# A change to a kernel

A Trainium2 kernel in raw Bass. Each change is traced through the code before it is run; then its result is given, and at the end why.

## The inputs

From the reference program:

~~~python
kernel_name = 'mk_xattn_ffn_d4_seqx_r8_9af2fc'
~~~

The reference program's inputs, by name, type and shape:

~~~text
x: float32 [16, 256, 128]
ctx_512: float32 [16, 1601, 64]
L0_xattn_Wk: float32 [128, 128]
L0_xattn_bk: float32 [128]
L0_xattn_Wq: float32 [128, 128]
L0_xattn_bq: float32 [128]
L0_xattn_Wv: float32 [128, 128]
L0_xattn_bv: float32 [128]
L0_xattn_Wck: float32 [64, 128]
L0_xattn_bck: float32 [128]
L0_xattn_Wcq: float32 [128, 128]
L0_xattn_bcq: float32 [128]
L0_xattn_Wcv: float32 [64, 128]
L0_xattn_bcv: float32 [128]
L0_xattn_Wp: float32 [128, 128]
L0_xattn_bp: float32 [128]
L0_ffn_hasher_w: float32 [32, 128]
L0_ffn_keys: float32 [32, 32]
L0_ffn_values_down: float32 [32, 128, 32]
L0_ffn_values_up: float32 [32, 32, 128]
L0_ffn_scale: float32 [1]
L1_xattn_Wq: float32 [128, 128]
L1_xattn_Wkv: float32 [256, 64]
L1_xattn_Wo: float32 [128, 128]
L1_ffn_w1: float32 [512, 128]
L1_ffn_conv_w: float32 [512, 1, 3]
L1_ffn_conv_b: float32 [512]
L1_ffn_w2: float32 [128, 512]
L2_xattn_ln1_g: float32 [128]
L2_xattn_ln1_b: float32 [128]
L2_xattn_ln2_g: float32 [128]
L2_xattn_ln2_b: float32 [128]
L2_xattn_a1_wq: float32 [16, 128, 32]
L2_xattn_a1_wk: float32 [16, 128, 32]
L2_xattn_a1_wv: float32 [16, 128, 32]
L2_xattn_a1_li1_w: float32 [512, 128]
L2_xattn_a1_li1_b: float32 [128]
L2_xattn_a1_lnx_g: float32 [128]
L2_xattn_a1_lnx_b: float32 [128]
L2_xattn_a1_lny_g: float32 [128]
L2_xattn_a1_lny_b: float32 [128]
L2_xattn_a1_ln3_g: float32 [128]
L2_xattn_a1_ln3_b: float32 [128]
L2_xattn_a1_li2_w: float32 [128, 512]
L2_xattn_a1_li2_b: float32 [512]
L2_xattn_a1_li3_w: float32 [512, 128]
L2_xattn_a1_li3_b: float32 [128]
L2_xattn_a2_wq: float32 [16, 128, 32]
L2_xattn_a2_wk: float32 [16, 64, 32]
L2_xattn_a2_wv: float32 [16, 64, 32]
L2_xattn_a2_li1_w: float32 [512, 128]
L2_xattn_a2_li1_b: float32 [128]
L2_xattn_a2_lnx_g: float32 [128]
L2_xattn_a2_lnx_b: float32 [128]
L2_xattn_a2_lny_g: float32 [64]
L2_xattn_a2_lny_b: float32 [64]
L2_xattn_a2_ln3_g: float32 [128]
L2_xattn_a2_ln3_b: float32 [128]
L2_xattn_a2_li2_w: float32 [128, 512]
L2_xattn_a2_li2_b: float32 [512]
L2_xattn_a2_li3_w: float32 [512, 128]
L2_xattn_a2_li3_b: float32 [128]
L2_ffn_Wg: float32 [8, 128]
L2_ffn_ln_scale: float32 [8, 128]
L2_ffn_ln_bias: float32 [8, 128]
L2_ffn_W1: float32 [8, 128, 32]
L2_ffn_b1: float32 [8, 32]
L2_ffn_W2: float32 [8, 32, 128]
L2_ffn_b2: float32 [8, 128]
L3_xattn_Wq: float32 [128, 128]
L3_xattn_bq: float32 [128]
L3_xattn_Wk: float32 [64, 128]
L3_xattn_bk: float32 [128]
L3_xattn_Wv: float32 [64, 128]
L3_xattn_bv: float32 [128]
L3_xattn_Wo: float32 [128, 128]
L3_xattn_bo: float32 [128]
L3_ffn_Wg: float32 [16, 128]
L3_ffn_We_gate: float32 [16, 64, 128]
L3_ffn_We_up: float32 [16, 64, 128]
L3_ffn_We_down: float32 [16, 128, 64]
L3_ffn_Ws_gate: float32 [256, 128]
L3_ffn_Ws_up: float32 [256, 128]
L3_ffn_Ws_down: float32 [128, 256]
L3_ffn_Wsg: float32 [1, 128]
~~~

## The kernel

This version passes the check below. Parts that the changes do not touch are left out, as marked.

~~~python
from contextlib import ExitStack
import concourse.bass as bass
from concourse import mybir
F32 = mybir.dt.float32
BF16 = mybir.dt.bfloat16
U32 = mybir.dt.uint32
ALU = mybir.AluOpType
ACT = mybir.ActivationFunctionType
AX = mybir.AxisListType
P = 128
BATCH, TOK, C, CC, NKEY = 16, 256, 128, 64, 1601
HEADS = 16
QUADS = HEADS // 4
QT = TOK // P
# ... lines 15 to 29 left out
class Sems:
    def __init__(self, nc, ctx, stage, names):
        self.work = {n: ctx.enter_context(nc.semaphore(f"{stage}_{n}")) for n in names + ["iter_done"]}
        self.go = {e: ctx.enter_context(nc.semaphore(f"{stage}_go_{e}")) for e in ("pe", "act", "dve", "pool")}
    def __getitem__(self, name):
        return self.work[name]
    def end_iteration(self, eng, who):
        eng.drain().then_inc(self["iter_done"], 1)
        eng.wait_ge(self.go[who], 1)
        eng.sem_clear(self.go[who])
    def next_iteration(self, sp):
        sp.wait_ge(self["iter_done"], 4)
        nums = sorted(s.num for s in self.work.values())
        if nums[-1] - nums[0] + 1 == len(nums):
            sp.sem_clear(range(nums[0], nums[-1] + 1))
        else:
            for s in self.work.values():
                sp.sem_clear(s)
        for s in self.go.values():
            sp.sem_inc(s, 1)
class Chain:
    def __init__(self, eng, sem):
        self.eng, self.sem, self.n = eng, sem, 0
# ... lines 53 to 56 left out
class Mem:
    def __init__(self, nc, ctx, stage):
        self.nc, self.ctx, self.stage = nc, ctx, stage
    def __call__(self, name, shape, dt=F32):
        return self.ctx.enter_context(self.nc.sbuf_tensor(f"{self.stage}_{name}", shape, dt))
def load_weights(nc, ctx, stage, pairs, prepare=None):
# ... lines 63 to 76 left out
def ln_stats(dve, S, L, tiles, rows=None):
    for t, x in enumerate(tiles):
        ins = dve.bn_stats(L.st[0:x.shape[0], t, :], x)
    L.chain(ins)
    for t, x in enumerate(tiles):
        ins = dve.bn_aggr(L.mv[0:x.shape[0], t, :], L.st[0:x.shape[0], t, :])
# ... lines 83 to 88 left out
def ln_rstd(pool, S, L, k, nt):
    pool.wait_ge(S["ln_var"], k + 1)
    pool.tensor_scalar(L.ve[:, 0:nt, :], L.mv[:, 0:nt, 1:2], EPS, None, ALU.add).then_inc(S["ln_eps"], 1)
    pool.wait_ge(S["ln_eps"], k + 1)
    pool.tensor_tensor(L.rs[:, 0:nt, :], L.ve[:, 0:nt, :], L.mh[:, 0:nt, :], ALU.pow).then_inc(S["ln_rstd"], 1)
# ... lines 94 to 106 left out
        self.chain, self.count = chain, 0
# ... lines 108 to 110 left out
        self.tiles, self.chunks = key_tiles(nk), key_chunks(nk)
# ... lines 112 to 119 left out
        self.S4, self.bank, self.ident = G.S4, G.bank, G.ident
        self.scale = scale
        self.probs = sb("probs", [P, bufs, 4 * TOK])
        self.unit_max = sb("unit_max", [P, QT, 4, 4])
        self.negmax = sb("negmax", [P, QT, 4])
        self.negmax_row = sb("negmax_row", [4, 2, TOK], BF16)
PIECES = 4
class Ev:
    def __init__(self, kind, s=None, g=0, t=0, i=0, k=0, nxt=False, job=None, src=0, j=0, c=0, part=0, quad=0, r=0):
        self.kind, self.s, self.g, self.t, self.i, self.k, self.nxt = kind, s, g, t, i, k, nxt
        self.job, self.src, self.j, self.c, self.part, self.quad, self.r = job, src, j, c, part, quad, r
# ... lines 131 to 135 left out
    with_tail, with_core, with_next = cur >= 1, 0 <= cur < BATCH, cur + 1 < BATCH
    cross, own = sources[0], sources[1:]
    steps = [(s, g, t) for s in sources for g in range(QUADS) for t in range(s.T)]
# ... lines 139 to 151 left out
    for s, g, nxt, start, stop in windows:
# ... lines 153 to 192 left out
    plan = [Ev("begin")]
# ... lines 194 to 204 left out
        e.cur = cur
        e.batch = cur - 1 if e.kind in ("pv", "quad_out") and e.nxt else cur + 1 if e.nxt else cur
# ... lines 207 to 209 left out
    plan = [e for cur in range(-1, BATCH + 1) for e in segment8(sources, cur)]
# ... lines 211 to 228 left out
        if e.kind in SIDE8:
# ... lines 230 to 270 left out
def attention8(nc, G, stage, x_in, x_out, w, with_self):
# ... lines 272 to 277 left out
    W = KW + ns * TOK
# ... lines 279 to 282 left out
    with ExitStack() as ctx:
# ... lines 284 to 286 left out
        x_sb = [sb(f"x{p}", [P, QT, C]) for p in range(2)]
        ctxT = [sb(f"ctxT{p}", [CC, NKEY]) for p in range(2)]
        x_res, res = sb("x_res", [P, QT, C]), sb("res", [P, QT, C])
        xn = sb("xn", [P, QT, C])
        xnT = sb("xnT", [C, TOK])
        qk = sb("qk", [P, W])
        parts = sb("parts", [P, 3, W], BF16)
        stack = [sb(f"stack{p}", [P, HEADS // 2, W], BF16) for p in range(2)]
        v_sb = [[sb(f"v_sb{i}{p}", [P, s.T, HEADS, V8]) for i, s in enumerate(sources)] for p in range(2)]
        junk = sb("junk", [P, 2, TOK]) if with_self else None
        out_sb = sb("out_sb", [P, n_quads, TOK])
        inv = sb("inv1", [P, 4, QT, 1])
        attn = sb("attn", [P, QT, C])
        more = sb("more", [P, 4, QT, 8])
        attnT = sb("attnT", [C, TOK])
        L = LnMem(sb, QT)
# ... lines 303 to 306 left out
        W_sb = {n: sb(n, list(w[n].shape)) for n in names_w + names_b}
# ... lines 308 to 312 left out
        max_bank = [G.S4[:, 1, 1, :], G.bank[2][:, :], G.bank[3][:, :]]
        out_bank, side_bank = G.bank[0], G.bank[1]
        S = Sems(nc, ctx, stage, ["x_in", "ctx_in", "ahead_in", "x_res_in", "ln_done", "side_ps", "side_done", "part0", "left",
                                  "part1", "part2", "parts_out", "stacked_first", "stacked_rest", "max_in0", "max_in1", "max_scores0", "max_scores1",
                                  "max_taken", "max_rows", "scores0", "scores1", "probs", "masked", "pv", "heads_out",
                                  "x_out", "dve_own"] + LN_SEMS)
# ... lines 319 to 327 left out
        load_weights(nc, ctx, stage, [(W_sb[n][...], w[n]) for n in names_w + names_b], prepare)
# ... lines 329 to 371 left out
        plan, n_turns = schedule8(sources)
# ... lines 373 to 638 left out
        def program_pool(pool):
            for e in plan:
                made = e.cur + 1
                if e.kind == "scores":
                    s, b, i = e.s, e.i % BUFS8, e.i
                    k0, n = s.tiles[e.t]
                    if s.mask:
                        pool.wait_ge(S["probs"], 2 * i + 2)
                        q0 = first_query(s, e.t)
                        some = A.probs[0:n, b, :].rearrange("p (h q) -> p h q", q=TOK)[:, :, q0:q0 + P]
                        pool.affine_select(out=some, in_=some, pattern=[[0, 4], [1, P]], compare_op=ALU.is_ge, fill=0.0,
                                           base=q0 - k0, channel_multiplier=-1).then_inc(S["masked"], 1)
                        pool.wait_ge(S["masked"], e.masked)
                if e.kind == "ln_rstd":
                    ln_rstd(pool, S, L, made, QT)
                    pool.wait_ge(S["ln_rstd"], made + 1)
                if e.kind == "split":
                    c, k = piece(e.j), n_pieces * made + e.j + 1
                    pool.wait_ge(S["side_done"], e.after)
                    if e.j == 0 and made >= 1:
                        pool.wait_ge(S["parts_out"], 16 * outs * made)
                    pool.tensor_copy(parts[:, 0, c], qk[:, c]).then_inc(S["part0"], 1)
                    pool.wait_ge(S["part0"], k)
                    pool.tensor_tensor(qk[:, c], qk[:, c], parts[:, 0, c], ALU.subtract).then_inc(S["left"], 1)
                    pool.wait_ge(S["left"], k)
                    pool.tensor_copy(parts[:, 1, c], qk[:, c]).then_inc(S["part1"], 1)
                    pool.wait_ge(S["part1"], k)
                    pool.tensor_tensor(parts[:, 2, c], qk[:, c], parts[:, 1, c], ALU.subtract).then_inc(S["part2"], 1)
            S.end_iteration(pool, "pool")
        with nc.Block() as block:
# ... lines 669 to 681 left out
            def _(pool):
                program_pool(pool)
# ... lines 684 to 689 stand in the diff
        super().__init__(nk, None, 0, 0, 0)
        self.own = own
# ... lines 692 to 695 left out
    def unit32(self, k):
        if self.own:
            return k, None, 0
# ... lines 699 to 705 stand in the diff
    def put(i, slot, kind, **k):
        at.setdefault((i, slot), []).append(Ev(kind, **k))
    def prepare(i, slot, nxt, kind, **k):
        ahead = i < 0
# ... lines 710 to 729 left out
    else:
# ... lines 731 to 740 left out
        for quad in range(1, QUADS + 1):
# ... lines 742 to 746 left out
            for k in range(s.NU):
                prepare(base + slots[k], 0, nxt, "unit", g=g, k=k, r=int(k == s.NU - 1))
            prepare(base + 6, 0, nxt, "turn", g=g)
# ... lines 750 to 800 stand in the diff
            if s.pairs[e.j][1] - s.pairs[e.j][0] == 2:
                added[e.i] = len(added) + 1
# ... lines 803 to 821 stand in the diff
    s = Source32(nk, own)
    T = s.T
# ... lines 824 to 826 left out
    with ExitStack() as ctx:
        sb = Mem(nc, ctx, stage)
        x_sb = [sb(f"x{p}", [P, QT, C]) for p in range(2)]
        x_res, res = sb("x_res", [P, QT, C]), sb("res", [P, QT, C])
        if own:
            x1, xn = sb("x_own", [P, QT, C]), sb("xn", [P, QT, C])
            kept = sb("kept", [P, BUFS32, 2, 4, P])
            ctx_sb = None
        else:
            ctx_sb = [sb(f"ctx{p}", [P, T, CC]) for p in range(2)]
            minus, shift = sb("ln_minus", [P, T + QT, 1]), sb("ln_shift", [P, T + QT, 1])
        xqT = [sb(f"xqT{p}", [C, TOK]) for p in range(2)]
        yT = [sb(f"yT{p}", [P, TOK if own else len(s.pairs) * P]) for p in range(2)]
        kw = TOK if own else 2 * len(s.pairs) * P
        qk_f, qk_b = sb("qk_f", [P, sets, QUADS, TOK + kw]), sb("qk_b", [P, sets, QUADS, TOK + kw], BF16)
        v_sb = sb("v_sb", [P, 2, T, HEADS * D32])
        unit_max = sb("unit_max", [P, 2, QT, 4, 4])
        negmax = sb("negmax", [P, 2, QT, P])
        negmax_row = sb("negmax_row", [P, sets, QUADS, TOK], BF16)
        probs = sb("probs", [P, BUFS32, 4, 2, TOK])
        added = sb("added", [P, ADDS32, 4, TOK])
        out_sb = sb("out_sb", [P, 2, 2 * TOK])
        inv = sb("inv", [P, TOK])
        attnT = sb("attnT", [P, sets, QUADS, TOK])
# ... lines 851 to 853 left out
        W_sb = {n: sb(n, list(w[n].shape)) for n in names_w}
        W_sb.update({n: sb(n, [P] + list(w[n].shape)[1:]) for n in names_y})
        w_out = sb("w_out", [P, QUADS, C])
        L = LnMem(sb, QT if own else T + QT)
        score_bank = [G.S4[:, h // 2, h % 2, :] for h in range(4)]
        out_bank, side_bank, max_bank = G.bank[0], G.bank[1], G.bank[2:4]
        n_tiles = T + QT
        ln_piece = [range(n_tiles * j // LN_PIECES, n_tiles * (j + 1) // LN_PIECES) for j in range(LN_PIECES)]
        S = Sems(nc, ctx, stage, ["x_in", "ctx_in", "ahead_in", "x_res_in", "x1", "x1_out", "ln_stats", "ln_done", "side_ps",
                                  "side_done", "cast", "max_scores0", "max_scores1", "max_taken", "max_rows", "scores0",
                                  "scores1", "scores2", "scores3", "probs", "added", "kept", "sums", "heads_out", "normed",
                                  "x_out", "dve_own", "ln_minus", "ln_shift"] + LN_SEMS)
        def prepare(pool, chain):
# ... lines 867 to 874 left out
        else:
            w_rows = [(w_out[:, :, :], w["w_out"])]
        w_rows += [(W_sb[n][r:r + cy, :], w[n]) for n in names_y for r in range(0, P, cy)]
# ... lines 878 to 892 stand in the diff
            return [(k, t) + s.tiles[t] for k, t in enumerate(range(*s.pairs[e.j]))]
        def ln_tile(p, t):
            return ctx_sb[p][0:s.tiles[t][1], t, :] if t < T else x_sb[p][:, t - T, :]
        def load(sp, b, p, sem):
            sp.dma_start(x_sb[p][:, :, :], x_in[b].rearrange("(t p) c -> p t c", p=P)).then_inc(S[sem], 16)
            if not own:
                full = nk // P * P
# ... lines 900 to 928 stand in the diff
                    bank = max_bank[e.u % 2]
                    if e.cast:
# ... lines 931 to 937 stand in the diff
                            ins = pe.matmul(bank[:, t * n:(t + 1) * n], q[rows(h), t * P:(t + 1) * P], k[rows(h), c0:c0 + n],
# ... lines 939 to 943 left out
                if e.kind == "scores":
                    if e.i >= 1:
# ... lines 946 to 952 stand in the diff
                                      start=True, stop=False, skip_group_check=True)
                        for h in range(4):
                            ins = pe.matmul(score_bank[h][0:n, m * TOK:(m + 1) * TOK], ones_b[D32 * h:D32 * h + 1, 0:n],
                                            row[D32 * h:D32 * h + 1, :], start=False, stop=True, skip_group_check=True)
                            if t == s.pairs[e.j][1] - 1:
# ... lines 958 to 967 stand in the diff
                    for m, t, k0, n in tiles_of(e):
# ... lines 969 to 981 left out
                if e.kind == "sums":
                    t0, t1 = s.pairs[e.j]
                    n = s.tiles[t0][1]
                    if e.added:
                        pe.wait_ge(S["added"], e.added)
# ... lines 987 to 990 left out
                    ins.then_inc(S["sums"], 1)
                if e.kind in SIDE32:
# ... lines 993 to 1002 stand in the diff
                        pe.matmul(side_bank[:, 0:TOK], W_sb["wq"][:, cols], xqT[m][:, :], start=True, stop=True)
                        ins = pe.matmul(side_bank[:, TOK:2 * TOK], W_sb["wk"][:, cols], yT[m][:, :], start=True, stop=True)
                    if e.kind == "q":
                        ins = pe.matmul(side_bank[:, 0:TOK], W_sb["wq"][:, cols], xqT[m][:, :], start=True, stop=True)
                    if e.kind == "k":
                        if e.u >= 2:
                            pe.wait_ge(S["max_taken"], e.u - 1)
                        c0, n = k_cols(e, 0)
                        pe.matmul(side_bank[:, 0:n], W_sb["wk"][0:CC, cols], yT[m][0:CC, c0:c0 + n], start=True,
                                  stop=True).then_inc(S["side_ps"], 1)
                        c0, n = k_cols(e, 1)
# ... lines 1014 to 1018 left out
                    if e.kind == "v" and not own:
                        n = s.tiles[2 * e.j][1]
                        pe.matmul(side_bank[0:n, :], yT[m][0:CC, e.j * P:e.j * P + n], W_sb["wv"][0:CC, :], start=True,
                                  stop=True).then_inc(S["side_ps"], 1)
                        if 2 * e.j + 1 < T:
                            if e.u >= 2:
                                pe.wait_ge(S["max_taken"], e.u - 1)
                            pe.matmul(max_bank[e.u % 2][:, :], yT[m][CC:2 * CC, e.j * P:(e.j + 1) * P], W_sb["wv"][CC:2 * CC, :],
# ... lines 1027 to 1053 stand in the diff
                    n, m = s.tiles[t0][1], s.pairs[e.j][1] - t0
                    if e.free:
                        act.wait_ge(S["sums"], e.free)
                    for h in range(4):
                        act.wait_ge(S[f"scores{h}"], e.i + 1)
                        act.activation(probs[0:n, b, h, 0:m, :].rearrange("p m q -> p (m q)"), score_bank[h][0:n, 0:m * TOK],
# ... lines 1060 to 1112 stand in the diff
                chain(ins)
                for t in range(QT):
                    ins = dve.bn_aggr(L.mv[:, t, :], L.st[:, t, :])
                ins.then_inc(S["ln_var"], 1)
            def apply(n, outs, xs):
                dve.wait_ge(S["ln_rstd"], n)
                for t in range(QT):
# ... lines 1120 to 1125 stand in the diff
                    dve.wait_ge(S[f"max_scores{e.u % 2}"], e.u // 2 + 1)
                    if qt is None:
# ... lines 1128 to 1131 left out
                    ins.then_inc(S["max_taken"], 1)
                    if e.last:
                        dve.wait_ge(S["max_taken"], e.u + 1)
                        dve.tensor_reduce(negmax[:, e.g % 2, :, 0:P:D32], unit_max[:, e.g % 2, :, :, 0:len(s.chunks)], AX.X,
                                          ALU.max, negate=True).then_inc(S["max_rows"], 1)
                if e.kind == "k":
                    n = k_cols(e, 1)[1]
                    dve.wait_ge(S[f"max_scores{e.u % 2}"], e.u // 2 + 1)
                    dve.tensor_copy(k_tiles(e, 1), max_bank[e.u % 2][:, 0:n].rearrange("p (j n) -> p j n", n=P)
# ... lines 1141 to 1161 stand in the diff
                    dve.wait_ge(S["side_ps"], e.n + 1)
# ... lines 1163 to 1189 stand in the diff
                    chain(ins)
                    for t in ln_piece[e.j]:
                        n = ln_tile(p, t).shape[0]
# ... lines 1193 to 1199 stand in the diff
                    pool.wait_ge(S["probs"], 4 * e.i + 4)
                    if own:
                        for k in range(2):
                            pool.affine_select(out=kept[:, b, k, :, :], in_=probs[:, b, :, k, k * P:(k + 1) * P],
                                               pattern=[[0, 4], [-1, P]], compare_op=ALU.is_gt, fill=0.0, base=0,
                                               channel_multiplier=1).then_inc(S["kept"], 1)
                    if e.free:
                        pool.wait_ge(S["sums"], e.free)
# ... lines 1208 to 1260 stand in the diff
    def __init__(self, G):
# ... lines 1262 to 1266 left out
        ins = pe.transpose(bank[0:tile.shape[1], t * P:(t + 1) * P], tile, ident[:, :])
# ... lines 1268 to 1283 left out
def mlp32(nc, G, stage, xo_in, skip_in, add_in, out, w, last_ln):
    KH = w["li2_w"].shape[1] // P
    AHEAD = 3
    with ExitStack() as ctx:
# ... lines 1288 to 1290 left out
        W_sb = {n: sb(n, list(w[n].shape)) for n in names_w}
        xo, skip, add = ([sb(f"{n}{j}", [P, FT, C]) for j in range(AHEAD)] for n in ("xo", "skip", "add"))
        xn, total, res = ([sb(f"{n}{j}", [P, FT, C]) for j in range(2)] for n in ("xn", "total", "res"))
        nT = [sb(f"nT{j}", [C, FTOK]) for j in range(2)]
        hT = sb("hT", [P, 6, FTOK])
        L, LO = LnMem(sb, FT), LnMem(Mem(nc, ctx, f"{stage}_out"), FT)
        S = Sems(nc, ctx, stage, [f"{n}_in{j}" for n in ("xo", "skip", "add") for j in range(AHEAD)]
                 + ["xn", "xnT_ps", "nT", "h_ps", "h", "down", "base", "total", "res", "x_out0", "x_out1", "dve_own", "pool_own",
                    "out_var", "out_eps", "out_rstd"] + LN_SEMS)
# ... lines 1300 to 1303 left out
        load_weights(nc, ctx, stage, [(W_sb[n][...], w[n]) for n in names_w], prepare)
        plan = mlp_plan(KH, last_ln)
        def over_tiles(v):
            return v[:, :].rearrange("p (t c) -> p t c", t=1).to_broadcast([P, FT, C])
        def loaded(i):
            return 16 * (i // AHEAD + 1)
# ... lines 1310 to 1312 left out
                def load(i):
                    j = i % AHEAD
                    sp.dma_start(xo[j][:, :, :], token_tiles(xo_in)[i]).then_inc(S[f"xo_in{j}"], 16)
                    sp.dma_start(skip[j][:, :, :], token_tiles(skip_in)[i]).then_inc(S[f"skip_in{j}"], 16)
                    if not last_ln:
                        sp.dma_start(add[j][:, :, :], token_tiles(add_in)[i]).then_inc(S[f"add_in{j}"], 16)
# ... lines 1319 to 1466 left out
def experts(nc, G, stage, x_in, out, w, kind):
# ... lines 1468 to 1474 left out
    with ExitStack() as ctx:
# ... lines 1476 to 1479 left out
        W_sb = {n: sb(n, list(w[n].shape)) for n in names_w}
# ... lines 1481 to 1484 left out
        res = [sb(f"res{j}", [P, FT, C]) for j in range(2)]
# ... lines 1486 to 1494 left out
        total, inv, sig = (sb(n, [P, FT, 1]) for n in ("total", "inv", "sig"))
# ... lines 1496 to 1501 left out
        L = LnMem(sb, FT)
        S = Sems(nc, ctx, stage, ["x_in0", "x_in1", "x_in2", "x_in3", "z", "xh", "xz", "zT_ps", "zT", "xhT_ps", "xhT", "hash_ps",
                                  "hash", "logits_ps", "logits", "best", "weight", "gates", "parts", "gT_ps", "gT", "up_ps",
                                  "act", "h", "down", "res", "x_out0", "x_out1", "dve_own", "pool_own"] + LN_SEMS)
# ... lines 1506 to 1508 left out
        load_weights(nc, ctx, stage, [(W_sb[n][...], w[n]) for n in names_w]
                     + [(spread[j * EG:(j + 1) * EG, :], w["spread"]) for j in range(PARTS)], prepare)
# ... lines 1511 to 1531 left out
        plan = expert_plan(kind, NH)
# ... lines 1533 to 1785 left out
def bit_ffn(nc, G, stage, x_in, out, w):
# ... lines 1787 to 1791 left out
    with ExitStack() as ctx:
        sb = Mem(nc, ctx, stage)
        banks = Banks(G).all
        W_sb = {n: sb(n, list(w[n].shape)) for n in ("w1", "w2", "conv_w", "conv_b")}
        x = [sb(f"x{j}", [P, FT, C]) for j in range(AHEAD)]
        z, res = ([sb(f"{n}{j}", [P, FT, C]) for j in range(2)] for n in ("z", "res"))
        top, unit, per = (sb(n, [P, FT, 1]) for n in ("top", "unit", "per"))
# ... lines 1799 to 1815 left out
        L = LnMem(sb, FT)
        S = Sems(nc, ctx, stage, [f"x_in{j}" for j in range(AHEAD)]
                 + ["z", "zq", "zT_ps", "zT", "cv_ps", "s", "top", "units", "whole", "q", "qT_ps", "qT", "y_ps", "res", "x_out0",
                    "x_out1", "dve_own"] + LN_SEMS)
# ... lines 1820 to 1827 left out
        load_weights(nc, ctx, stage, [(W_sb[n][...], w[n]) for n in W_sb], prepare)
# ... lines 1829 to 1883 left out
        plan = bit_plan()
# ... lines 1885 to 2057 left out
def program(nc, d, out):
    with ExitStack() as ctx:
        G = Globals()
        G.S4 = ctx.enter_context(nc.psum_tensor("scores_ps", [P, 2, 2, 512], F32))
        G.bank = [ctx.enter_context(nc.psum_tensor(f"bank{i}", [P, 512], F32)) for i in range(4)]
        sb = Mem(nc, ctx, "shared")
        G.ident = sb("ident", [P, P])
        G.spread32 = sb("spread32", [97, 97])
        G.past = sb("past", [P, QT, TOK])
        load_weights(nc, ctx, "shared", [(G.ident[:, :], d["ident"]),
                                         (G.spread32[:, :], d["spread32"]), (G.past[:, :, :], d["past"])])
        G.ctxT, G.ctx = d["ctxT"], d["ctx_512"]
# ... lines 2070 to 2158 left out
~~~

## The check

Each version is built for the chip and then run in the instruction-level simulator with its race detector on. The run must end, and the outputs must be finite and agree with the reference within bounds. A version can fail by a data race, a semaphore race, a deadlock, NaN or inf, wrong values, a read of memory that it has not written, or a refusal by the build. The simulator fills memory that was never written with NaN and refuses most reads of bytes that still belong to an earlier tile. The race detector takes semaphore waits and drains, with what follows from them, as order. Queue order serves between TensorE's matmuls and transposes, except in the row-tile case below; on another engine it does not order a compute instruction's write after an earlier compute instruction's read, whatever the distance. It also counts as data races, when nothing orders them, two engines on one PSUM bank and 32-partition quadrant, reads included; two matmuls from different row tiles of one tiling mode into one bank and quadrant; and two Pool instructions in which different Q7 cores both read or both write the same 16 partitions, the cores being counted from each operand's start partition. A wait on an engine's compute instruction covers its earlier compute instructions. Most reads of SBUF or PSUM bytes last written under another tensor's name are refused, padding included.

## Change 1, to the kernel above

~~~diff
--- before.py
+++ after.py
@@ -684,6 +684,7 @@
 D32 = 32
 LAG32, BUFS32, ADDS32 = 2, 4, 2
 LN_PIECES = 5
+AHEAD32 = ("ln1", "ln2", "ln3", "ln4", "ln_stats", "ln_rstd", "ln_apply", "ctx", "x_turned")
 SIDE32 = ("turn", "qk", "q", "k", "v", "ctx", "x_turned", "proj")
 class Source32(Source):
     def __init__(self, nk, own):
@@ -699,7 +700,8 @@
         if k >= QT * 4 * self.full:
             return k - QT * 4 * self.full, None, self.full
         return k % 4, k // 4 % QT, k // 4 // QT
-def schedule32(s, with_tail, with_core, with_next, with_ahead):
+def segment32(s, cur):
+    with_tail, with_core, with_next, with_ahead = cur >= 1, 0 <= cur < BATCH, 0 <= cur + 1 < BATCH, cur + 2 < BATCH
     steps = [(g, j) for g in range(QUADS) for j in range(len(s.pairs))]
     n_steps, per_quad = len(steps), len(s.pairs)
     at, units_at = {}, {}
@@ -750,51 +752,69 @@
         proj_at = (3, 2)
     if with_tail:
         put(*proj_at, "proj")
-    plan = []
+    plan, zero = [Ev("begin")], cur * n_steps
     last = max([n_steps - 1] * with_core + [LAG32 - 1] * with_tail + [i for i, _ in at] + list(units_at))
     for i in range(last + 1):
         units, k = units_at.get(i, []), i - LAG32
         if with_core and i < n_steps:
-            plan.append(Ev("scores", s=s, g=steps[i][0], j=steps[i][1], i=i))
+            plan.append(Ev("scores", s=s, g=steps[i][0], j=steps[i][1], i=zero + i))
         first = 1 if any(e.kind in "kv" and not s.own for e in at.get((i, 0), [])) else 2
         plan += at.get((i, 0), []) + units[0:first]
         pv = with_core and 0 <= k < n_steps - LAG32 or with_tail and -LAG32 <= k < 0
         if pv:
-            plan.append(Ev("pv", s=s, g=steps[k][0], j=steps[k][1], i=k))
+            plan.append(Ev("pv", s=s, g=steps[k][0], j=steps[k][1], i=zero + k))
         plan += units[first:first + 1] + at.get((i, 1), [])
         if pv:
-            plan.append(Ev("sums", s=s, g=steps[k][0], j=steps[k][1], i=k))
+            plan.append(Ev("sums", s=s, g=steps[k][0], j=steps[k][1], i=zero + k))
             if steps[k][1] == per_quad - 1:
-                plan += [Ev("take", g=steps[k][0]), Ev("norm", g=steps[k][0], i=k)]
+                plan += [Ev("take", g=steps[k][0], i=zero + k), Ev("norm", g=steps[k][0], i=zero + k)]
         plan += units[first + 1:]
         if with_core and i < n_steps:
-            plan.append(Ev("mix", s=s, g=steps[i][0], j=steps[i][1], i=i))
+            plan.append(Ev("mix", s=s, g=steps[i][0], j=steps[i][1], i=zero + i))
         plan += at.get((i, 2), [])
+    for e in plan:
+        e.cur = cur
+        e.batch = cur
+        if e.kind in AHEAD32 or s.own and e.kind in ("qk", "unit") and not e.nxt:
+            e.batch = cur + 2
+        elif e.nxt:
+            e.batch = cur + 1
+        elif e.kind == "proj":
+            e.batch = cur - 1
+        elif e.kind in ("pv", "sums", "take", "norm"):
+            e.batch = e.i // n_steps
+    return plan
+def schedule32(s):
+    plan = [e for cur in range(-2, BATCH + 1) for e in segment32(s, cur)]
     n = u = casts = takes = 0
-    side, cast, rows, summed, normed, added, norms = {}, {}, {}, {}, {}, {}, []
+    side, cast, rows, summed, added = {}, {}, {}, {}, {}
     for e in plan:
+        if e.kind == "begin":
+            e.after = side.get(("x_turned", 0, e.cur + 1))
+        if e.kind == "ln4":
+            e.after = side.get(("x_turned", 0, e.batch - 1))
         if e.kind in SIDE32:
             e.n = n
             n += 1
-            side[e.kind, e.g, e.nxt] = n
+            side[e.kind, e.g, e.batch] = n
         if e.kind == "unit" or not s.own and (e.kind == "k" or e.kind == "v" and 2 * e.j + 1 < s.T):
             e.u = u
             u += 1
         if e.kind in ("q", "k"):
             e.cast = casts = casts + 1
-            cast[e.g, e.nxt, e.kind, e.c] = casts
+            cast[e.g, e.batch, e.kind, e.c] = casts
         if e.kind == "qk":
-            cast[e.g, e.nxt, "k", 0] = n
+            cast[e.g, e.batch, "k", 0] = n
         if e.kind == "unit":
             h, qt, c = s.unit32(e.k)
-            e.cast = cast.get((e.g, e.nxt, "k", c // 2))
+            e.cast = cast[e.g, e.batch, "k", c // 2]
             e.last = e.r == 1
             if e.last:
-                rows[e.g, e.nxt] = len(rows) + 1
+                rows[e.g, e.batch] = len(rows) + 1
         if e.kind == "turn":
-            e.rows = rows.get((e.g, e.nxt), 0)
+            e.rows = rows[e.g, e.batch]
         if e.kind == "scores":
-            e.turn = side.get(("turn", e.g, False)) if e.j == 0 else None
+            e.turn = side["turn", e.g, e.batch] if e.j == 0 else None
             e.free = summed.get(e.i - BUFS32)
         if e.kind == "mix":
             e.free = summed.get(e.i - ADDS32)
@@ -803,19 +823,13 @@
         if e.kind == "pv":
             e.takes = takes if e.j == 0 else 0
         if e.kind == "sums":
-            summed[e.i] = e.summed = len(summed) + 1
+            summed[e.i] = len(summed) + 1
             e.added = added.get(e.i)
-            last_sums = e.summed
         if e.kind == "take":
-            e.summed = last_sums
-            e.takes = takes = takes + 1
-            e.normed = normed.get(e.g - 2 if e.g >= 2 else e.g + 2)
-        if e.kind == "norm":
+            e.summed = summed[e.i]
+            takes += 1
+        if e.kind in ("take", "norm"):
             e.takes = takes
-            normed[e.g] = e.normed = len(normed) + 1
-            norms.append(e.i)
-        if e.kind == "proj":
-            e.normed = sum(k < 0 for k in norms)
     return plan
 def heads32(nc, G, stage, x_in, x1_out, x_out, w, own):
     nk, cy = (TOK, C) if own else (NKEY, CC)
@@ -878,15 +892,15 @@
         load_weights(nc, ctx, stage, [(W_sb[n][...], w[n]) for n in names_w] + w_rows, prepare)
         def rows(h):
             return slice(D32 * h, D32 * h + D32)
-        def of_set(p, nxt):
-            return (1 - p if nxt else p) if own else 0
-        def q_of(t, e, p):
-            return t[:, of_set(p, e.nxt), e.g, 0:TOK]
-        def k_of(t, e, p):
-            return t[:, of_set(p, e.nxt), e.g, TOK:TOK + kw]
+        def of_set(e):
+            return e.batch % 2 if own else 0
+        def q_of(t, e):
+            return t[:, of_set(e), e.g, 0:TOK]
+        def k_of(t, e):
+            return t[:, of_set(e), e.g, TOK:TOK + kw]
         def k_tiles(e, a):
             t0, t1 = 8 * e.c + a, min(8 * e.c + 8, T)
-            return k_of(qk_f, e, 0)[:, :].rearrange("p (j n) -> p j n", n=P)[:, t0:t1:2, :]
+            return k_of(qk_f, e)[:, :].rearrange("p (j n) -> p j n", n=P)[:, t0:t1:2, :]
         def k_cols(e, a):
             return 4 * P * e.c, len(range(8 * e.c + a, min(8 * e.c + 8, T), 2)) * P
         def tiles_of(e):
@@ -900,29 +914,34 @@
                 sp.dma_start(ctx_sb[p][:, 0:nk // P, :], G.ctx[b, 0:full].rearrange("(t p) c -> p t c", p=P)).then_inc(S[sem], 16)
                 sp.dma_start(ctx_sb[p][0:nk - full, nk // P, :], G.ctx[b, full:nk]).then_inc(S[sem], 16)
         loads = 16 if own else 48
-        def seg_sync(sp, plan, p, prev, cur, nxt, ahead, then):
-            if ahead is not None and prev is None and cur is None and nxt is None:
-                load(sp, ahead, p, "x_in")
-            if prev is not None:
-                sp.dma_start(x_res[:, :, :], (x1_out if own else x_in)[prev].rearrange("(t p) c -> p t c", p=P)
-                             ).then_inc(S["x_res_in"], 16)
-            if then is not None:
-                load(sp, then, 1 - p, "ahead_in")
+        plan = schedule32(s)
+        def program_sync(sp):
+            load(sp, 0, 0, "x_in")
             for e in plan:
+                prev, then = e.cur - 1, e.cur + 3
+                if e.kind == "begin":
+                    if prev >= 0:
+                        if own:
+                            sp.wait_ge(S["x1_out"], 16 * (prev + 1))
+                        sp.dma_start(x_res[:, :, :], (x1_out if own else x_in)[prev].rearrange("(t p) c -> p t c", p=P)
+                                     ).then_inc(S["x_res_in"], 16)
+                    if then < BATCH:
+                        if own and e.cur >= -1:
+                            sp.wait_ge(S["x1"], e.cur + 2)
+                        elif e.after:
+                            sp.wait_ge(S["side_ps"], e.after)
+                        load(sp, then, then % 2, "ahead_in")
                 if e.kind == "ln3":
-                    sp.wait_ge(S["x1"], 1)
-                    sp.dma_start(x1_out[ahead].rearrange("(t p) c -> p t c", p=P), x1[:, :, :]).then_inc(S["x1_out"], 16)
+                    sp.wait_ge(S["x1"], e.batch + 1)
+                    sp.dma_start(x1_out[e.batch].rearrange("(t p) c -> p t c", p=P), x1[:, :, :]).then_inc(S["x1_out"], 16)
                 if e.kind == "proj":
                     sp.wait_ge(S["side_done"], e.n + 1)
-                    sp.dma_start(x_out[prev].rearrange("(t p) c -> p t c", p=P), res[:, :, :]).then_inc(S["x_out"], 16)
-            if then is not None:
-                sp.wait_ge(S["ahead_in"], loads)
-            if own and ahead is not None:
-                sp.wait_ge(S["x1_out"], 16)
-            if prev is not None:
-                sp.wait_ge(S["x_out"], 16)
+                    sp.dma_start(x_out[e.batch].rearrange("(t p) c -> p t c", p=P), res[:, :, :]).then_inc(S["x_out"], 16)
+            if own:
+                sp.wait_ge(S["x1_out"], 16 * BATCH)
+            sp.wait_ge(S["x_out"], 16 * BATCH)
             S.next_iteration(sp)
-        def seg_pe(pe, plan, p, prev, cur, nxt, ahead, then):
+        def program_pe(pe):
             for e in plan:
                 if e.kind == "unit":
                     h, qt, c = s.unit32(e.k)
@@ -931,7 +950,7 @@
                         pe.wait_ge(S["side_done" if own else "cast"], e.cast)
                     if e.u >= 2:
                         pe.wait_ge(S["max_taken"], e.u - 1)
-                    q, k = q_of(qk_b, e, p), k_of(qk_b, e, p)
+                    q, k = q_of(qk_b, e), k_of(qk_b, e)
                     c0, n = s.chunks[c]
                     if qt is None:
                         for t in range(QT):
@@ -946,7 +965,7 @@
                         pe.wait_ge(S["probs"], 4 * e.i)
                     if e.turn:
                         pe.wait_ge(S["side_done"], e.turn)
-                    q, k, row = q_of(qk_f, e, p), k_of(qk_f, e, p), negmax_row[:, of_set(p, False), e.g, :]
+                    q, k, row = q_of(qk_f, e), k_of(qk_f, e), negmax_row[:, of_set(e), e.g, :]
                     for m, t, k0, n in tiles_of(e):
                         for h in range(4):
                             pe.matmul(score_bank[h][0:n, m * TOK:(m + 1) * TOK], k[rows(h), k0:k0 + n], q[rows(h), :],
@@ -958,10 +977,9 @@
                                 ins.then_inc(S[f"scores{h}"], 1)
                 if e.kind == "pv":
                     b = e.i % BUFS32
-                    v = v_sb[:, p if e.i >= 0 else 1 - p, :, :]
-                    if e.i >= 0:
-                        pe.wait_ge(S["probs"], 4 * e.i + 4)
-                    if e.i >= 0 and own:
+                    v = v_sb[:, e.batch % 2, :, :]
+                    pe.wait_ge(S["probs"], 4 * e.i + 4)
+                    if own:
                         pe.wait_ge(S["kept"], 2 * e.i + 2)
                     if e.takes:
                         pe.wait_ge(S["heads_out"], e.takes)
@@ -993,10 +1011,9 @@
                     if e.n >= 1:
                         pe.wait_ge(S["side_done"], e.n)
                     cols = slice(e.g * P, (e.g + 1) * P)
-                    m = 1 - p if e.nxt else p
+                    m = e.batch % 2
                     if e.kind == "turn":
-                        if e.rows:
-                            pe.wait_ge(S["max_rows"], e.rows)
+                        pe.wait_ge(S["max_rows"], e.rows)
                         for t in range(QT):
                             ins = pe.transpose(side_bank[:, t * P:(t + 1) * P], negmax[:, e.g % 2, t, :], G.ident[:, :])
                     if e.kind == "qk":
@@ -1027,27 +1044,27 @@
                                       start=True, stop=True).then_inc(S[f"max_scores{e.u % 2}"], 1)
                     if e.kind == "ctx":
                         if e.j == 0:
-                            pe.wait_ge(S["ln_done"], LN_PIECES)
+                            pe.wait_ge(S["ln_done"], LN_PIECES * (e.batch + 1))
                         for k, (t0, t1) in enumerate(s.pairs[4 * e.j:4 * e.j + 4]):
                             n = s.tiles[t0][1]
                             ins = pe.transpose(side_bank[0:CC * (t1 - t0), k * P:k * P + n],
-                                               ctx_sb[p][0:n, t0:t1, :].rearrange("p t c -> p (t c)"), G.ident[0:n, 0:n])
+                                               ctx_sb[m][0:n, t0:t1, :].rearrange("p t c -> p (t c)"), G.ident[0:n, 0:n])
                     if e.kind == "x_turned":
                         if own:
-                            pe.wait_ge(S["ln_done"], 1)
+                            pe.wait_ge(S["ln_done"], e.batch + 1)
                         for t in range(QT):
-                            ins = pe.transpose(side_bank[:, t * P:(t + 1) * P], xn[:, t, :] if own else x_sb[p][:, t, :],
+                            ins = pe.transpose(side_bank[:, t * P:(t + 1) * P], xn[:, t, :] if own else x_sb[m][:, t, :],
                                                G.ident[:, :])
                     if e.kind == "proj":
-                        pe.wait_ge(S["normed"], e.normed)
+                        pe.wait_ge(S["normed"], QUADS * (e.batch + 1))
                         for t in range(QT):
                             for g in range(QUADS):
-                                ins = pe.matmul(side_bank[:, t * C:(t + 1) * C], attnT[:, of_set(p, True), g, t * P:(t + 1) * P], w_out[:, g, :],
+                                ins = pe.matmul(side_bank[:, t * C:(t + 1) * C], attnT[:, of_set(e), g, t * P:(t + 1) * P], w_out[:, g, :],
                                                 start=(g == 0), stop=(g == QUADS - 1))
                     if own or e.kind not in ("k", "v"):
                         ins.then_inc(S["side_ps"], 1)
             S.end_iteration(pe, "pe")
-        def seg_act(act, plan, p, prev, cur, nxt, ahead, then):
+        def program_act(act):
             for e in plan:
                 if e.kind == "scores":
                     b, t0 = e.i % BUFS32, s.pairs[e.j][0]
@@ -1060,53 +1077,55 @@
                                        ACT.Exp, scale=scale).then_inc(S["probs"], 1)
                 if e.kind == "take":
                     act.wait_ge(S["sums"], e.summed)
-                    if e.normed:
-                        act.wait_ge(S["normed"], e.normed)
+                    if e.takes > 2:
+                        act.wait_ge(S["normed"], e.takes - 2)
                     act.activation(out_sb[:, e.g % 2, :], out_bank[:, :], ACT.Copy).then_inc(S["heads_out"], 1)
                 if e.kind == "ln_apply":
                     if e.j == 0:
-                        act.wait_ge(S["ln_shift"], 1)
+                        act.wait_ge(S["ln_shift"], e.batch + 1)
                     for t in ln_piece[e.j]:
-                        x = ln_tile(p, t)
+                        x = ln_tile(e.batch % 2, t)
                         n = x.shape[0]
                         ins = act.activation(x, x, ACT.Identity, bias=shift[0:n, t, :], scale=L.rs[0:n, t, :])
                     ins.then_inc(S["ln_done"], 1)
                 if e.kind in SIDE32 and e.kind != "proj" and not (own and e.kind in ("turn", "v")):
                     act.wait_ge(S["side_ps"], e.n + 1)
+                    m = e.batch % 2
                     if e.kind == "turn":
-                        ins = act.activation(negmax_row[:, of_set(p, e.nxt), e.g, :], side_bank[:, 0:TOK], ACT.Copy)
+                        ins = act.activation(negmax_row[:, of_set(e), e.g, :], side_bank[:, 0:TOK], ACT.Copy)
                     if e.kind == "qk":
-                        act.activation(qk_b[:, of_set(p, e.nxt), e.g, :], side_bank[:, :], ACT.Copy)
-                        ins = act.activation(qk_f[:, of_set(p, e.nxt), e.g, :], side_bank[:, :], ACT.Copy)
+                        act.activation(qk_b[:, of_set(e), e.g, :], side_bank[:, :], ACT.Copy)
+                        ins = act.activation(qk_f[:, of_set(e), e.g, :], side_bank[:, :], ACT.Copy)
                     if e.kind == "q":
-                        ins = act.activation(q_of(qk_f, e, p), side_bank[:, 0:TOK], ACT.Copy)
+                        ins = act.activation(q_of(qk_f, e), side_bank[:, 0:TOK], ACT.Copy)
                     if e.kind == "k":
                         n = k_cols(e, 0)[1]
                         ins = act.activation(k_tiles(e, 0), side_bank[:, 0:n].rearrange("p (j n) -> p j n", n=P), ACT.Copy)
                     if e.kind == "v":
                         n = s.tiles[2 * e.j][1]
-                        ins = act.activation(v_sb[0:n, 1 - p, 2 * e.j, :], side_bank[0:n, :], ACT.Copy)
+                        ins = act.activation(v_sb[0:n, m, 2 * e.j, :], side_bank[0:n, :], ACT.Copy)
                     if e.kind == "ctx":
                         pairs = s.pairs[4 * e.j:4 * e.j + 4]
                         n = sum(t1 - t0 == 2 for t0, t1 in pairs) * P
-                        ins = act.activation(yT[p][:, 4 * P * e.j:4 * P * e.j + n], side_bank[:, 0:n], ACT.Identity,
+                        ins = act.activation(yT[m][:, 4 * P * e.j:4 * P * e.j + n], side_bank[:, 0:n], ACT.Identity,
                                              bias=W_sb["lny_b"][:, 0:1], scale=W_sb["lny_g"][:, 0:1])
                         if pairs[-1][1] - pairs[-1][0] == 1:
-                            m = s.tiles[-1][1]
-                            ins = act.activation(yT[p][0:CC, 4 * P * e.j + n:4 * P * e.j + n + m], side_bank[0:CC, n:n + m],
+                            left = s.tiles[-1][1]
+                            ins = act.activation(yT[m][0:CC, 4 * P * e.j + n:4 * P * e.j + n + left], side_bank[0:CC, n:n + left],
                                                  ACT.Identity, bias=W_sb["lny_b"][0:CC, 0:1], scale=W_sb["lny_g"][0:CC, 0:1])
                     if e.kind == "x_turned":
                         if own:
-                            act.activation(yT[p][:, :], side_bank[:, 0:TOK], ACT.Identity, bias=W_sb["lny_b"][:, 0:1],
+                            act.activation(yT[m][:, :], side_bank[:, 0:TOK], ACT.Identity, bias=W_sb["lny_b"][:, 0:1],
                                            scale=W_sb["lny_g"][:, 0:1])
-                        ins = act.activation(xqT[p][:, :], side_bank[:, 0:TOK], ACT.Identity, bias=W_sb["lnx_b"][:, 0:1],
+                        ins = act.activation(xqT[m][:, :], side_bank[:, 0:TOK], ACT.Identity, bias=W_sb["lnx_b"][:, 0:1],
                                              scale=W_sb["lnx_g"][:, 0:1])
                     ins.then_inc(S["side_done"], 1)
             S.end_iteration(act, "act")
-        def seg_dve(dve, plan, p, prev, cur, nxt, ahead, then):
+        def program_dve(dve):
             chain = Chain(dve, S["dve_own"])
             L.begin(chain)
-            first = prev is None and cur is None and nxt is None
+            def loaded(b):
+                dve.wait_ge(S["ahead_in" if b else "x_in"], loads * max(b, 1))
             def stats(xs):
                 for t, x in enumerate(xs):
                     ins = dve.bn_stats(L.st[:, t, :], x)
@@ -1120,6 +1139,7 @@
                     ins = ln_apply(dve, L, t, outs[:, t, :], xs[:, t, :])
                 return ins
             for e in plan:
+                b, p = e.batch, e.batch % 2
                 if e.kind == "unit":
                     h, qt, c = s.unit32(e.k)
                     n, bank = s.chunks[c][1], max_bank[e.u % 2]
@@ -1141,21 +1161,23 @@
                                     ).then_inc(S["max_taken"], 1)
                 if e.kind == "v" and not own and 2 * e.j + 1 < T:
                     dve.wait_ge(S[f"max_scores{e.u % 2}"], e.u // 2 + 1)
-                    dve.tensor_copy(v_sb[:, 1 - p, 2 * e.j + 1, :], max_bank[e.u % 2][:, :]).then_inc(S["max_taken"], 1)
+                    dve.tensor_copy(v_sb[:, p, 2 * e.j + 1, :], max_bank[e.u % 2][:, :]).then_inc(S["max_taken"], 1)
                 if e.kind == "turn" and own:
                     dve.wait_ge(S["side_ps"], e.n + 1)
-                    dve.tensor_copy(negmax_row[:, 1 - p, e.g, :], side_bank[:, 0:TOK]).then_inc(S["side_done"], 1)
+                    dve.tensor_copy(negmax_row[:, p, e.g, :], side_bank[:, 0:TOK]).then_inc(S["side_done"], 1)
                 if e.kind == "v" and own:
                     dve.wait_ge(S["side_ps"], e.n + 1)
-                    dve.tensor_copy(v_sb[:, 1 - p, e.j, :], side_bank[:, :]).then_inc(S["side_done"], 1)
+                    dve.tensor_copy(v_sb[:, p, e.j, :], side_bank[:, :]).then_inc(S["side_done"], 1)
                 if e.kind == "norm":
                     dve.wait_ge(S["heads_out"], e.takes)
-                    if e.normed > 1:
-                        dve.wait_ge(S["normed"], e.normed - 1)
+                    if e.takes > 1:
+                        dve.wait_ge(S["normed"], e.takes - 1)
                     chain(dve.reciprocal(inv[:, :], out_sb[:, e.g % 2, TOK:2 * TOK]))
-                    dve.tensor_tensor(attnT[:, of_set(p, e.i < 0), e.g, :], out_sb[:, e.g % 2, 0:TOK], inv[:, :], ALU.mult).then_inc(S["normed"], 1)
+                    dve.tensor_tensor(attnT[:, of_set(e), e.g, :], out_sb[:, e.g % 2, 0:TOK], inv[:, :], ALU.mult).then_inc(S["normed"], 1)
                 if e.kind == "proj":
-                    dve.wait_ge(S["x_res_in"], 16)
+                    dve.wait_ge(S["x_res_in"], 16 * (b + 1))
+                    if b >= 1:
+                        dve.wait_ge(S["x_out"], 16 * b)
                     for t in range(QT):
                         ins = dve.tensor_tensor(x_res[:, t, :], x_res[:, t, :], W_sb["b_out"][:, :], ALU.add)
                     chain(ins)
@@ -1163,27 +1185,34 @@
                     dve.tensor_tensor(res[:, :, :].rearrange("p t c -> p (t c)"), side_bank[:, 0:TOK],
                                       x_res[:, :, :].rearrange("p t c -> p (t c)"), ALU.add).then_inc(S["side_done"], 1)
                 if e.kind == "ln1":
-                    if first:
-                        dve.wait_ge(S["x_in"], loads)
+                    loaded(b)
+                    if b >= 1:
+                        dve.wait_ge(S["ln_done"], b)
                     stats([x_sb[p][:, t, :] for t in range(QT)])
                 if e.kind == "ln2":
-                    chain(apply(1, x_sb[p], x_sb[p]))
+                    chain(apply(3 * b + 1, x_sb[p], x_sb[p]))
                     stats([x_sb[p][:, t, :] for t in range(QT)])
                 if e.kind == "ln3":
-                    chain(apply(2, x1, x_sb[p]))
+                    if b >= 1:
+                        dve.wait_ge(S["x1_out"], 16 * b)
+                    chain(apply(3 * b + 2, x1, x_sb[p]))
                     for t in range(QT):
                         ins = dve.tensor_tensor(x1[:, t, :], x1[:, t, :], W_sb["ln1_g"][:, :], ALU.mult)
                     chain(ins)
                     for t in range(QT):
                         ins = dve.tensor_tensor(x1[:, t, :], x1[:, t, :], W_sb["ln1_b"][:, :], ALU.add)
                     ins.then_inc(S["x1"], 1)
-                    dve.wait_ge(S["x1"], 1)
+                    dve.wait_ge(S["x1"], b + 1)
                     stats([x1[:, t, :] for t in range(QT)])
                 if e.kind == "ln4":
-                    apply(3, xn, x1).then_inc(S["ln_done"], 1)
+                    if e.after:
+                        dve.wait_ge(S["side_ps"], e.after)
+                    apply(3 * b + 3, xn, x1).then_inc(S["ln_done"], 1)
                 if e.kind == "ln_stats":
-                    if first and e.j == 0:
-                        dve.wait_ge(S["x_in"], loads)
+                    if e.j == 0:
+                        loaded(b)
+                        if b >= 1:
+                            dve.wait_ge(S["ln_shift"], b)
                     for t in ln_piece[e.j]:
                         x = ln_tile(p, t)
                         ins = dve.bn_stats(L.st[0:x.shape[0], t, :], x)
@@ -1193,7 +1222,7 @@
                         ins = dve.bn_aggr(L.mv[0:n, t, :], L.st[0:n, t, :])
                     ins.then_inc(S["ln_stats"] if e.j < LN_PIECES - 1 else S["ln_var"], 1)
             S.end_iteration(dve, "dve")
-        def seg_pool(pool, plan, p, prev, cur, nxt, ahead, then):
+        def program_pool(pool):
             for e in plan:
                 if e.kind == "mix" and s.pairs[e.j][1] - s.pairs[e.j][0] == 2:
                     b = e.i % BUFS32
@@ -1208,53 +1237,41 @@
                     pool.tensor_tensor(added[:, e.i % ADDS32, :, :], probs[:, b, :, 0, :], probs[:, b, :, 1, :],
                                        ALU.add).then_inc(S["added"], 1)
                 if e.kind in ("ln1", "ln2", "ln3"):
-                    ln_rstd(pool, S, L, int(e.kind[2]) - 1, QT)
+                    ln_rstd(pool, S, L, 3 * e.batch + int(e.kind[2]) - 1, QT)
                 if e.kind == "ln_rstd":
-                    pool.wait_ge(S["ln_stats"], LN_PIECES - 1)
-                    ln_rstd(pool, S, L, 0, n_tiles)
+                    pool.wait_ge(S["ln_stats"], (LN_PIECES - 1) * (e.batch + 1))
+                    if e.batch >= 1:
+                        pool.wait_ge(S["ln_done"], LN_PIECES * e.batch)
+                    ln_rstd(pool, S, L, e.batch, n_tiles)
                     pool.tensor_scalar(minus[:, :, :], L.mv[:, :, 0:1], -1.0, None, ALU.mult).then_inc(S["ln_minus"], 1)
-                    pool.wait_ge(S["ln_rstd"], 1)
-                    pool.wait_ge(S["ln_minus"], 1)
+                    pool.wait_ge(S["ln_rstd"], e.batch + 1)
+                    pool.wait_ge(S["ln_minus"], e.batch + 1)
                     pool.tensor_tensor(shift[:, :, :], minus[:, :, :], L.rs[:, :, :], ALU.mult).then_inc(S["ln_shift"], 1)
                 if e.kind == "q":
                     pool.wait_ge(S["side_done"], e.n + 1)
-                    pool.tensor_copy(q_of(qk_b, e, p), q_of(qk_f, e, p)).then_inc(S["cast"], 1)
+                    pool.tensor_copy(q_of(qk_b, e), q_of(qk_f, e)).then_inc(S["cast"], 1)
                 if e.kind == "k":
                     c0, c1 = 1024 * e.c, min(1024 * e.c + 1024, nk)
                     pool.wait_ge(S["side_done"], e.n + 1)
                     pool.wait_ge(S["max_taken"], e.u + 1)
-                    pool.tensor_copy(k_of(qk_b, e, p)[:, c0:c1], k_of(qk_f, e, p)[:, c0:c1]).then_inc(S["cast"], 1)
+                    pool.tensor_copy(k_of(qk_b, e)[:, c0:c1], k_of(qk_f, e)[:, c0:c1]).then_inc(S["cast"], 1)
             S.end_iteration(pool, "pool")
-        def batches(eng, seg):
-            def run(p, prev, cur, nxt, ahead, then):
-                plan = schedule32(s, prev is not None, cur is not None, nxt is not None, ahead is not None)
-                seg(eng, plan, p, prev, cur, nxt, ahead, then)
-            run(0, None, None, None, 0, 1)
-            run(1, None, None, 0, 1, 2)
-            run(0, None, 0, 1, 2, 3)
-            with eng.Fori(0, (BATCH - 4) // 4) as i:
-                for k in range(4):
-                    run(1 - k % 2, i * 4 + k, i * 4 + k + 1, i * 4 + k + 2, i * 4 + k + 3, i * 4 + k + 4)
-            run(1, BATCH - 4, BATCH - 3, BATCH - 2, BATCH - 1, None)
-            run(0, BATCH - 3, BATCH - 2, BATCH - 1, None, None)
-            run(1, BATCH - 2, BATCH - 1, None, None, None)
-            run(0, BATCH - 1, None, None, None, None)
         with nc.Block() as block:
             @block.sync
             def _(sp):
-                batches(sp, seg_sync)
+                program_sync(sp)
             @block.tensor
             def _(pe):
-                batches(pe, seg_pe)
+                program_pe(pe)
             @block.scalar
             def _(act):
-                batches(act, seg_act)
+                program_act(act)
             @block.vector
             def _(dve):
-                batches(dve, seg_dve)
+                program_dve(dve)
             @block.gpsimd
             def _(pool):
-                batches(pool, seg_pool)
+                program_pool(pool)
 def token_tiles(x):
     return x.rearrange("b t c -> (b t) c").rearrange("(s t p) c -> s p t c", t=FT, p=P)
 class Banks:
~~~

### Trace

1. Hunks in order.
   - Header: adds `AHEAD32`.
   - Scheduler: `schedule32` becomes `segment32(s, cur)`. Steps get a global `i=zero + i`, each event gets `e.batch`, and one plan covers `cur` from -2 to 16. The tables (`side`, `cast`, `rows`, `summed`) are keyed by batch, and `e.after` is new.
   - Addressing: `of_set`, `q_of` and `k_of` go by batch parity.
   - Sync program: one unrolled program. It loads `x_sb` and `ctx_sb` on `ahead_in`, loads `x_res`, stores `x1_out` and `x_out`, and waits on `x1`, `side_ps` and `x1_out`. The end-of-segment waits on `ahead_in`, `x1_out` and `x_out` go.
   - PE: cumulative waits on `ln_done`, `normed` and `probs`.
   - ACT: cumulative `normed` and `ln_shift`; `xqT` and `yT` by `m`.
   - DVE: `loaded(b)`, with added waits on `ln_done`, `x1_out`, `x_out`, `side_ps` and `ln_shift`.
   - Pool: cumulative `ln_*` counts.
   - End: `batches` is removed, and with it `end_iteration`/`next_iteration` between segments.

2. Removed order. Each segment used to end with a drain of four engines, clears of all work semaphores, and SP's wait for its DMAs. Now `S.next_iteration(sp)` runs once. Every buffer reused across segments must now be ordered without it, and every counting wait must be met only by the increments meant for it.

3. Plan keys. In own, `qk` without `nxt` at `cur` has batch cur+2, and a `unit` with `nxt` one segment later has batch (cur+1)+1, the same number. `cast[e.g, e.batch, "k", ...]` therefore finds it across segments. The placement lines inside `segment32` are left out. For the step counts, 1601 keys give 13 tiles and 7 pairs, so 28 steps a batch. For cur=0 `zero` is 0, and for cur=1 the tail k=-2 gives i=26 and `e.batch` 0, with `steps[-2]`. The last segment, cur=16, has i=446 and 447, batch 15. These agree.

4. `probs` and `added`. Could step 28 overwrite a probs slot still read from step 24? ACT waits `sums` at `summed[24]`, which is 25, and the PE's sums of step 24 follow its pv and its `added` wait. This closes, and it holds across a batch boundary because `i` is global.

5. `out_sb` and `attnT`. Take number 3 waits `normed >= 1`, and norm 2 waits `normed >= 1` before rewriting `inv`. Proj of batch b waits `normed >= 4*(b+1)`, which norms in order produce. The counts fit.

6. LN scratch.
   - Own: may `ln1` of batch 1 write `L.st` and `L.mv` while earlier readers run? It waits `ln_done >= 1`, after ln4 of batch 0, which itself needed `ln_rstd` 3.
   - Cross: `ln_stats` waits `ln_shift >= b`, after Pool's last read of `L.mv`. Pool waits `ln_done >= 5*b` before rewriting `rs` and `shift`, which ACT reads.
   - Both close.

7. `xn`, `x1`, `xqT` and `yT`. `xn` is rewritten in ln4 after `side_ps` of x_turned(b-1). `x1` is rewritten after `x1_out >= 16*b`. `xqT[m]` is written by ACT after `side_ps` of its transpose, which covers earlier PE reads since a wait on an engine's compute instruction covers its earlier compute instructions.

8. `x_res` and `res`. SP waits `side_done >= e.n + 1` at proj before storing `res`, so the next segment's load of `x_res` follows its reader. `res` is rewritten after `x_out >= 16*b`. Each of these semaphores has one DMA in flight: store b+1 of `x1_out` needs `x1 >= b+2`, whose producer waited for `x1_out >= 16*(b+1)`. No mixing occurs there.

9. `ahead_in`, own case. Can two loads be outstanding on this one semaphore? The lines are `load(sp, then, then % 2, "ahead_in")` with `sp.wait_ge(S["x1"], e.cur + 2)`.
   - cur=-2: load of batch 1, no wait.
   - cur=-1: wait `x1 >= 1`, then load of batch 2. `x1 >= 1` comes from ln3 of batch 0, which depends only on `x_in >= 16`. SP's own `ln3` event of segment -2 waits the same value.
   - So load 2 is issued with nothing saying that load 1 has landed.

10. The consumer: `dve.wait_ge(S["ahead_in" if b else "x_in"], loads * max(b, 1))`. For b=1 this is `ahead_in >= 16`. Load 1 gives 16 and load 2 gives 16, both possibly pending. The wait for batch 1 can be met by increments of load 2, leaving `x_sb[1]` not fully written when ln1 reads it. Middle trip, cur=0: load 3 waits `x1 >= 2`, which proves load 1 done through DVE, but load 2 can still be out. The wait for batch 2 (`>= 32`) then has loads 2 and 3 behind it. The pattern repeats up to load 15, issued at cur=12.

11. Cross case. SP waits `side_ps >= e.after`, x_turned of batch cur+1. At cur=-1 that is batch 0, again fed by `x_in`, and load 2 adds three DMAs of 16 beside load 1's three. `ahead_in >= 48` can be filled by a mixture of six.

12. Does queue order rescue it? All are SP DMAs. The Trainium skill (DMA: Bandwidth & Descriptors) states that completion is not FIFO per issuing engine, and that two DMAs in flight sharing one semaphore let a wait pass before the earlier has fully landed; one semaphore per in-flight slot is what it asks for. The old code issued one load per segment and waited `ahead_in >= loads` on SP before the clear, so no two loads overlapped. That wait is among the removed lines, and nothing printed replaces it. The `x_sb` overwrite itself is ordered by `x1` or `side_ps`, so the fault is the count.

13. Remaining. At the end, `x_out >= 256` and the drains of four engines stand before the clears. `v_sb` and negmax rows for the next batch are ordered by PE queue order plus `side_ps`, or `max_scores` for DVE's `v_sb` copies in cross, given the unseen placement that also ordered them within a segment. No new SBUF is allocated.

14. Weighing. Buffer reuse is covered by added waits or by those already there. `ahead_in` lost its serialising wait, and consecutive loads share the counter, so DVE's wait for one batch can be met by the next batch's increments. That arises already at batch 1. The likely report is a semaphore race on `ahead_in`. What remains in doubt is whether the detector takes one SP queue's DMA increments as ordered.

Verdict before the run: it fails with a semaphore race (chance of passing: 27 in 100).

### Result

The version failed with a semaphore race.

~~~text
SemaphoreRace: DVE (I-63793) waits for semaphore $134 own_ahead_in >= 16, which can be met by SP (I-58415) (incremented it to 16) and also by SP (I-58419) (incremented it to 32): on hardware the wait may pass after either.
~~~

## Trying a fix

Steps 9, 10 and 12 found this: DVE's wait `own_ahead_in >= 16` is `loaded(1)`. SP (I-58415) is likely the load of batch 1 (to 16) and SP (I-58419) that of batch 2 (to 32), issued on `x1 >= 1` with the first possibly pending. Step 11 has the cross form.

~~~diff
--- before.py
+++ after.py
@@ -931,5 +931,5 @@
                         elif e.after:
                             sp.wait_ge(S["side_ps"], e.after)
-                        load(sp, then, then % 2, "ahead_in")
+                        load(sp, then, then % 2, "ahead_in" if then % 2 else "x_in")
                 if e.kind == "ln3":
                     sp.wait_ge(S["x1"], e.batch + 1)
@@ -1126,5 +1126,5 @@
             L.begin(chain)
             def loaded(b):
-                dve.wait_ge(S["ahead_in" if b else "x_in"], loads * max(b, 1))
+                dve.wait_ge(S["ahead_in" if b % 2 else "x_in"], loads * (b // 2 + 1))
             def stats(xs):
                 for t, x in enumerate(xs):
~~~

Even batches now count on `x_in`, odd ones on `ahead_in`, each to `loads * (b // 2 + 1)`. Load b+2 follows `x1 >= b + 1` in own, or `side_ps` of x_turned(b) in cross, and so follows DVE's wait for batch b. No semaphore is added, and the peak counts fall. The risk is a hidden second fault, chiefly buffer reuse across the removed segment ends, where the placement lines are left out. Chance of passing: 74 in 100.

The patched version passed the check.

The pass confirms that counting loads by batch parity cures the race, though it was not run on a chip. Both loads can still be in flight. An SP wait for the previous load would also serve, at the cost of that overlap. "The peak counts fall" is loose: `ahead_in` in own falls from 240 to 128, but `x_in` rises from 16 to 128. In cross, that x_turned(b) follows DVE's wait rests on left-out placement lines.

## Why change 1 failed

The Trainium skill (DMA: Bandwidth & Descriptors) gives the rule: two DMAs in flight on one semaphore let a wait pass before the earlier one has landed, seen on trn2 as stale reads. A chip could therefore read stale `x_sb`; this was not run on one. Before the change, the removed `sp.wait_ge(S["ahead_in"], loads)` and the clear at each segment's end kept the loads on `ahead_in` apart.

The trace in hindsight. The forecast was right. Steps 9, 10 and 12 decided it: they found the second load issued without proof of the first, the wait that either can meet, and the lost SP wait.

Step 11 extends the fault to the cross case. By the printed lines it holds there too, but the message names only own, so no run showed it. The patched version splits the counts in both cases.

The doubt in step 14, whether one SP queue's increments count as ordered, is settled: the checker does not take them so. Step 13 rested on unseen placement for `v_sb` and the negmax rows; the patched version changes neither.

One clause of step 10 is false: in the failing version `x1 >= 2` does not prove load 1 done, because it follows DVE's wait `ahead_in >= 16`, which load 2's increments can meet. The verdict does not rest on that clause. Step 12 is too broad in saying that the old code issued one load per segment and that no two loads overlapped: its first segment issued the load of batch 0 on `x_in` and that of batch 1 on `ahead_in`, and both could be in flight. Only the loads on `ahead_in` were kept apart. Step 1 lists `summed` among the tables keyed by batch, but it is keyed by the global step `e.i`, as step 4 uses it.

To carry over. When per-segment semaphore clears and end-of-segment DMA waits are replaced by running counts, check for each wait on a DMA semaphore that a transfer which the wait does not count is issued only after that wait, or after the transfers that it does count have landed. Transfers that one wait counts together, such as the three DMAs of a cross load, may be in flight at once.
